# A change to a kernel

A Trainium2 kernel in Tile for eight cores. Each change is traced through the code before it is run; then its result is given, and at the end why.

## The inputs

From the reference program:

~~~python
kernel_name = 'mk_seq_preln_d1_jaxref_r4_0fe826'
_drawn_inputs = setup_float32
def setup_float32(seed: int=0):
    np.random.seed(seed)
    _w = jnp.asarray
    def _L0_attn_setup():
        import jax, jax.numpy as jnp
        import numpy as np
        N_HEADS = 16
        key = jax.random.key(0)
        ks = jax.random.split(key, 6)
        B, C, E = (2, 512, 256)
        s = 1.0 / np.sqrt(E)
        return {'x': jax.random.normal(ks[0], (B, C, E), jnp.float32), 'Wq': jax.random.normal(ks[1], (E, E), jnp.float32) * s, 'Wk': jax.random.normal(ks[2], (E, E), jnp.float32) * s, 'Wv': jax.random.normal(ks[3], (E, E), jnp.float32) * s, 'Wo': jax.random.normal(ks[4], (E, E), jnp.float32) * s, 'bo': jnp.zeros((E,), jnp.float32)}
    _L0_attn_in = _L0_attn_setup()
    def _L0_ffn_setup():
        import jax, jax.numpy as jnp
        import numpy as np
        BLOCK_SIZE = 32
        FP6_E2M3_MAX = 7.5
        def _build_fp6_e2m3_grid():
            vals = set()
            for bits in range(64):
                s = bits >> 5 & 1
                e = bits >> 3 & 3
                m = bits & 7
                v = m / 8.0 if e == 0 else (1.0 + m / 8.0) * 2.0 ** (e - 1)
                vals.add(-v if s else v)
            return np.array(sorted(vals), dtype=np.float32)
        _GRID = jnp.asarray(_build_fp6_e2m3_grid())
        def _nearest_on_grid(x, grid):
            idx = jnp.clip(jnp.searchsorted(grid, x), 0, grid.shape[0] - 1)
            idx_lo = jnp.maximum(idx - 1, 0)
            v_hi = grid[idx]
            v_lo = grid[idx_lo]
            return jnp.where(jnp.abs(x - v_lo) <= jnp.abs(x - v_hi), v_lo, v_hi)
        def _mx_quantize(t, eps=1e-30):
            rows, K = t.shape
            blocks = t.reshape(rows, K // BLOCK_SIZE, BLOCK_SIZE)
            scales = jnp.maximum(jnp.max(jnp.abs(blocks), axis=-1) / FP6_E2M3_MAX, eps)
            q = _nearest_on_grid(blocks / scales[..., None], _GRID)
            return (q, scales)
        key = jax.random.key(0)
        k1, k2, k3 = jax.random.split(key, 3)
        x = jax.random.normal(k1, (8, 2048, 256), dtype=jnp.float32)
        weight = jax.random.normal(k2, (256, 256), dtype=jnp.float32) * 0.02
        bias = jax.random.normal(k3, (256,), dtype=jnp.float32) * 0.02
        return {'x': x, 'weight': weight, 'bias': bias}
    _L0_ffn_in = _L0_ffn_setup()
    _d = {'L0_attn_x': _L0_attn_in['x'], 'L0_attn_Wq': _L0_attn_in['Wq'], 'L0_attn_Wk': _L0_attn_in['Wk'], 'L0_attn_Wv': _L0_attn_in['Wv'], 'L0_attn_Wo': _L0_attn_in['Wo'], 'L0_attn_bo': _L0_attn_in['bo'], 'L0_ffn_weight': _L0_ffn_in['weight'], 'L0_ffn_bias': _L0_ffn_in['bias']}
    _x0 = _d['L0_attn_x']
    _d['L0_attn_x'] = jax.random.normal(jax.random.fold_in(jax.random.key(0), 1), (4, 2048, 256), dtype=_x0.dtype)
    del _x0
    return _d
def setup_float32(seed=0):
    import zlib
    import numpy as np
    out = dict(_drawn_inputs(seed))
    spreads = {'L0_attn_bo': (0.0, 0.1)}
    factors = {'L0_ffn_bias': 2.938}
    for name, (base, spread) in spreads.items():
        noise = np.random.default_rng([zlib.crc32(name.encode()), seed]).standard_normal(out[name].shape)
        drawn = base * np.exp(spread * noise) if base else spread * noise
        out[name] = jnp.asarray(drawn.astype(out[name].dtype))
    for name, factor in factors.items():
        out[name] = (out[name] * factor).astype(out[name].dtype)
    return out
def setup_inputs():
    return {k: jnp.asarray(v).astype(jnp.bfloat16) for k, v in setup_float32(0).items()}
~~~

## The kernel

This version passes the check below. Lines that stand in the diff are not repeated here, as marked.

~~~python
from concourse import mybir
import concourse.bass as bass
from concourse.kernels.custom_comms.mesh import tile_mesh_allgather_device
A = mybir.AluOpType
F = mybir.dt.float32
B = mybir.dt.bfloat16
# ... lines 7 to 30 stand in the diff
    with (
# ... lines 32 to 62 stand in the diff
                                pattern=[[1, 64]], channel_multiplier=-1)
        fillreg = nc.gpsimd.snap(nc.gpsimd.partition_id() % 2 * 1065353216)
        nc.gpsimd.affine_select(out=mask[64:128], in_=mask[64:128], compare_op=A.not_equal, fill=fillreg, base=0,
# ... lines 66 to 88 stand in the diff
            cur = t[:].bitcast(F)
            for i in range(3):
                a = wp.tile([128, n], F, name=f"rs_a{n}")
                eng.tensor_tensor(a[:], cur, cur, op=A.mult)
                eng.tensor_tensor(a[:], a[:], vh[:], op=A.mult)
                eng.tensor_scalar(a[:], a[:], -0.5, 1.5, op0=A.mult, op1=A.add)
                eng.tensor_tensor(y, cur, a[:], op=A.mult)
                cur = y
# ... lines 97 to 151 stand in the diff
            sc = wp.tile([128, 8], F, name=tag + "sc")
            nc.vector.tensor_scalar(sc[:], bm[:], 1.0 / 7.5, 1e-30, op0=A.mult, op1=A.max)
            ri = wp.tile([128, 8], F, name=tag + "ri")
            nc.vector.reciprocal(ri[:], sc[:])
            t = wp.tile([128, 256], F, name=tag + "t")
            t3 = t[:].rearrange("p (b k) -> p b k", k=32)
            eng.tensor_tensor(t3, v3, ri[:].unsqueeze(2).broadcast_to([128, 8, 32]), op=A.mult)
            c = wp.tile([128, 256], F, name=tag + "c")
            nc.vector.tensor_single_scalar(c[:].bitcast(I), t[:].bitcast(I), 0x7F800000, op=A.bitwise_and)
            nc.vector.tensor_scalar(c[:], c[:], 1.0, 1.5 * 2.0**20, op0=A.max, op1=A.mult)
            u = wp.tile([128, 256], F, name=tag + "u")
            eng.tensor_tensor(u[:], t[:], c[:], op=A.add)
            eng.tensor_tensor(u[:], u[:], c[:], op=A.subtract)
# ... lines 165 to 252 stand in the diff
            bob = cp.tile([128, 256], F, name="bob")
# ... lines 254 to 310 stand in the diff
~~~

## The check

Each version is built for the chip and then run in the instruction-level simulator with its race detector on. The run must end, and the outputs must be finite and agree with the reference within bounds. A version can fail by a data race, a semaphore race, a deadlock, NaN or inf, wrong values, a read of memory that it has not written, or a refusal by the build. The simulator fills memory that was never written with NaN and refuses most reads of bytes that still belong to an earlier tile. Tile gives a tile its slot at its first write; tiles of one tag take their slots in the order in which the code first writes them, while other ready work may be reordered; a deadlock over slots is found when the kernel is built.

## Change 1, to the kernel above

~~~diff
--- before.py
+++ after.py
@@ -7,24 +7,18 @@
 I = mybir.dt.int32
 AF = mybir.ActivationFunctionType
 X = mybir.AxisListType.X
+ET = mybir.EngineType
 GROUPS = [list(range(8))]
 NT = 16
 EPS = 1e-5
 VW = 18
+CHUNKS = [[0, 1], [2, 3], [4, 5], [6], [7]]
+LAG = 2
 def input_shard_spec():
     return {"L0_attn_x": (("core_a", "core_b"), None, None)}
-def diag_units():
-    return [
-        [(0, 0, 512)],
-        [(1, 128, 384), (5, 384, 128)],
-        [(2, 128, 384), (6, 384, 128)],
-        [(3, 256, 256), (4, 256, 256)],
-    ]
 def kernel(tc, ins, outs):
     nc = tc.nc
     out = outs[0]
-    pid = nc.partition_id()
-    par = nc.snap(pid % 2) if hasattr(nc, "snap") else pid % 2
     x = ins["L0_attn_x"]
     wts = {n: ins["L0_attn_W" + n] for n in "qkvo"}
     wf, bo, bf = ins["L0_ffn_weight"], ins["L0_attn_bo"], ins["L0_ffn_bias"]
@@ -32,31 +26,42 @@
         tc.sbuf_pool(name="cst", bufs=1) as cp,
         tc.sbuf_pool(name="wk", bufs=2) as wp,
         tc.psum_pool(name="ps", bufs=1) as pp,
+        tc.manual_schedule(engines={ET.PE, ET.Activation}),
     ):
+        par = nc.sync.snap(nc.sync.partition_id() % 2)
         xall = cp.tile([128, NT, 256], B, name="xall")
         xv = x[0].rearrange("(t h r) e -> r h t e", h=2, r=64)
-        for half in range(2):
-            ts = slice(8 * half, 8 * half + 8)
-            nc.sync.dma_start(out=xall[0:64, ts, :], in_=xv[:, bass.ds(par, 1), ts, :])
-            nc.sync.dma_start(out=xall[64:128, ts, :], in_=xv[:, bass.ds(1 - par, 1), ts, :])
-        w = {}
-        for n in "qkvo":
-            w[n] = cp.tile([128, 2, 256], B, name="w" + n)
-            nc.scalar.dma_start(out=w[n][:], in_=wts[n].rearrange("(k p) n -> p k n", p=128))
-        wfs = cp.tile([128, 2, 256], B, name="wfs")
-        nc.scalar.dma_start(out=wfs[:], in_=wf.rearrange("(k p) n -> p k n", p=128))
-        bo1 = cp.tile([1, 256], B, name="bo1")
-        nc.scalar.dma_start(out=bo1[:], in_=bo[:].rearrange("(o n) -> o n", o=1))
-        bf1 = cp.tile([1, 256], B, name="bf1")
-        nc.scalar.dma_start(out=bf1[:], in_=bf[:].rearrange("(o n) -> o n", o=1))
         xq = cp.tile([128, 8, 256], B, name="xq")
         xqv = x[0].rearrange("(u b h r) e -> b r h u e", b=2, h=2, r=64)
+        w = {n: cp.tile([128, 2, 256], B, name="w" + n) for n in "qkvo"}
+        wfs = cp.tile([128, 2, 256], B, name="wfs")
+        def load_x(a, b):
+            nc.sync.dma_start(out=xall[0:64, a:b, :], in_=xv[:, bass.ds(par, 1), a:b, :])
+            nc.sync.dma_start(out=xall[64:128, a:b, :], in_=xv[:, bass.ds(1 - par, 1), a:b, :])
+        load_x(0, 4)
+        load_x(4, 8)
+        load_x(8, 16)
+        for n in "kqvo":
+            nc.scalar.dma_start(out=w[n][:], in_=wts[n].rearrange("(k p) n -> p k n", p=128))
+        nc.gpsimd.dma_start(out=wfs[:], in_=wf.rearrange("(k p) n -> p k n", p=128))
+        bo1 = cp.tile([1, 256], B, name="bo1")
+        nc.gpsimd.dma_start(out=bo1[:], in_=bo[:].rearrange("(o n) -> o n", o=1))
+        bf1 = cp.tile([1, 256], B, name="bf1")
+        nc.gpsimd.dma_start(out=bf1[:], in_=bf[:].rearrange("(o n) -> o n", o=1))
         for b in range(2):
             nc.sync.dma_start(out=xq[64 * b : 64 * b + 64, :, :], in_=xqv[b][:, bass.ds(par, 1), :, :])
         ident = cp.tile([128, 128], B, name="ident")
         nc.gpsimd.memset(ident[:], 0.0)
         nc.gpsimd.affine_select(out=ident[:], in_=ident[:], compare_op=A.not_equal, fill=1.0, base=0,
                                 pattern=[[-1, 128]], channel_multiplier=1)
+        pm = cp.tile([128, 2], F, name="pm")
+        it = cp.tile([128, 1], I, name="it")
+        nc.gpsimd.iota(it[:], pattern=[[0, 1]], base=0, channel_multiplier=1)
+        nc.vector.tensor_scalar(it[:], it[:], 4, 1, op0=A.logical_shift_right, op1=A.bitwise_and)
+        nc.vector.tensor_copy(pm[:, 1:2], it[:])
+        nc.vector.tensor_scalar(pm[:, 0:1], pm[:, 1:2], -1.0, 1.0, op0=A.mult, op1=A.add)
+        epsc = cp.tile([128, 1], F, name="epsc")
+        nc.vector.memset(epsc[:], EPS)
         mask = cp.tile([128, 64], B, name="mask")
         nc.gpsimd.memset(mask[:], 1.0)
         nc.gpsimd.affine_select(out=mask[0:64], in_=mask[0:64], compare_op=A.is_ge, fill=0.0, base=0,
@@ -66,23 +71,17 @@
                                 pattern=[[0, 64]], channel_multiplier=0)
         ones = cp.tile([1, 128], B, name="ones")
         nc.gpsimd.memset(ones[:], 1.0)
-        pm = cp.tile([128, 2], F, name="pm")
-        it = cp.tile([128, 1], I, name="it")
-        nc.gpsimd.iota(it[:], pattern=[[0, 1]], base=0, channel_multiplier=1)
-        nc.vector.tensor_scalar(it[:], it[:], 4, 1, op0=A.logical_shift_right, op1=A.bitwise_and)
-        nc.vector.tensor_copy(pm[:, 1:2], it[:])
-        nc.vector.tensor_scalar(pm[:, 0:1], pm[:, 1:2], -1.0, 1.0, op0=A.mult, op1=A.add)
         vaug = cp.tile([128, NT, 16, VW], B, name="vaug")
-        nc.gpsimd.memset(vaug[:, :, :, 16:18], 1.0)
-        NPH = 3
+        nc.gpsimd.memset(vaug[:, 0:4, :, 16:18], 1.0)
         phs = []
-        for i in range(NPH):
-            ph = cp.tile([128, 2, 4, 128], B, name=f"ph{i}")
-            nc.gpsimd.memset(ph[:, :, :, 0:64], 0.0)
+        for i in range(6):
+            ph = cp.tile([128, 2, 2, 2, 128], B, name=f"ph{i}")
+            nc.gpsimd.memset(ph[:, :, :, :, 0:64], 0.0)
             phs.append(ph)
+        nc.gpsimd.memset(vaug[:, 4:16, :, 16:18], 1.0)
         def rsqrt(eng, y, v, n):
             vh = wp.tile([128, n], F, name=f"rs_v{n}")
-            eng.tensor_scalar(vh[:], v, EPS, None, op0=A.add)
+            eng.tensor_scalar(vh[:], v, 1.0, EPS, op0=A.mult, op1=A.add)
             t = wp.tile([128, n], I, name=f"rs_t{n}")
             nc.vector.tensor_single_scalar(t[:], vh[:].bitcast(I), 1, op=A.logical_shift_right)
             nc.vector.tensor_scalar(t[:], t[:], -1.0, 1597463007.0, op0=A.mult, op1=A.add)
@@ -97,55 +96,82 @@
         xnT = cp.tile([128, 2, NT * 128], B, name="xnT")
         kT = cp.tile([128, 2, NT * 128], B, name="kT")
         qT = cp.tile([128, 2, 2, 1024], B, name="qT")
-        def stage_in(half):
-            t0 = 8 * half
-            st = wp.tile([128, 8, 6], F, name="st")
-            mv = wp.tile([128, 8, 2], F, name="mv")
-            for i in range(8):
+        xT4 = xnT[:].rearrange("p e (t r) -> p e t r", r=128)
+        def stage_in(g):
+            t0 = 4 * g
+            early = g == 0
+            st = wp.tile([128, 4, 6], F, name="st")
+            mv = wp.tile([128, 4, 2], F, name="mv")
+            for i in range(4):
                 nc.vector.bn_stats(st[:, i], xall[:, t0 + i])
                 nc.vector.bn_aggr(mv[:, i], st[:, i])
-            rs = wp.tile([128, 8], F, name="rs")
-            rsqrt(nc.vector, rs[:], mv[:, :, 1], 8)
-            xn = wp.tile([128, 8, 256], B, name="xn")
-            for i in range(8):
+            rs = wp.tile([128, 4], F, name="rs")
+            if early:
+                nc.scalar.activation(rs[:], mv[:, :, 1], AF.Sqrt, bias=epsc[:])
+                nc.vector.reciprocal(rs[:], rs[:])
+                dummy = wp.tile([128, 1], F, name="dummy")
+                nc.scalar.activation(dummy[:], epsc[:], AF.Exp)
+            else:
+                rsqrt(nc.gpsimd, rs[:], mv[:, :, 1], 4)
+            xn = wp.tile([128, 4, 256], B, name="xn")
+            for i in range(4):
                 nc.vector.tensor_scalar(xn[:, i], xall[:, t0 + i], mv[:, i, 0:1], rs[:, i : i + 1],
                                         op0=A.subtract, op1=A.mult)
-            for q4 in range(2):
-                ta = t0 + 4 * q4
-                tp = pp.tile([128, 2, 512], B, name="tp", tag="m", bufs=1)
-                for i in range(4):
+            if not early:
+                yield 2
+            tp = pp.tile([128, 2, 512], B, name="tp", tag="m", bufs=1)
+            for i in range(4):
+                for e in range(2):
+                    nc.tensor.transpose(tp[:, e, 128 * i : 128 * i + 128],
+                                        xn[:, i, 128 * e : 128 * e + 128], ident[:])
+            cs = slice(128 * t0, 128 * t0 + 512)
+            if early:
+                nc.vector.tensor_copy(xnT[:, 0, cs], tp[:, 0])
+                nc.scalar.copy(xnT[:, 1, cs], tp[:, 1])
+            else:
+                nc.vector.tensor_copy(xnT[:, :, cs], tp[:])
+            yield 1
+            if early:
+                ps2 = pp.tile([128, 2, 512], F, name="psk0", tag="s", bufs=3)
+            for m in range(2):
+                if early:
+                    ps = ps2[:, m]
+                else:
+                    ps = pp.tile([128, 512], F, name="psk", tag="m", bufs=1)[:]
+                for e in range(2):
+                    nc.tensor.matmul(ps, lhsT=w["k"][:, e, 128 * m : 128 * m + 128], rhs=xnT[:, e, cs],
+                                     start=e == 0, stop=e == 1)
+                if early:
+                    nc.scalar.copy(kT[:, m, cs], ps)
+                else:
+                    nc.vector.tensor_copy(kT[:, m, cs], ps)
+                yield 1
+            qs = slice(256 * g, 256 * g + 256)
+            psq = pp.tile([128, 2, 512] if early else [128, 2, 256], F, name="psq0" if early else "psq",
+                          tag="s" if early else "m", bufs=3 if early else 1)
+            for m in range(2):
+                for e in range(2):
+                    nc.tensor.matmul(psq[:, m, 0:256], lhsT=w["q"][:, e, 128 * m : 128 * m + 128],
+                                     rhs=xT4[:, e, t0 : t0 + 4, 0:64], start=e == 0, stop=e == 1)
+            for hp in range(2):
+                nc.vector.tensor_scalar(qT[:, hp, :, qs], psq[:, :, 0:256], pm[:, hp : hp + 1],
+                                        None, op0=A.mult)
+            yield 1
+            if early:
+                psv2 = pp.tile([128, 2, 512], F, name="psv0", tag="s", bufs=3)
+            for t2 in range(2):
+                if early:
+                    ps = psv2[:, t2].rearrange("p (t n) -> p t n", n=256)
+                else:
+                    ps = pp.tile([128, 2, 256], F, name="psv", tag="m", bufs=1)[:]
+                t = t0 + 2 * t2
+                for i in range(2):
                     for e in range(2):
-                        nc.tensor.transpose(tp[:, e, 128 * i : 128 * i + 128],
-                                            xn[:, 4 * q4 + i, 128 * e : 128 * e + 128], ident[:])
-                nc.vector.tensor_copy(xnT[:, :, 128 * ta : 128 * ta + 512], tp[:])
-            xT4 = xnT[:].rearrange("p e (t r) -> p e t r", r=128)
-            for m in range(2):
-                ps = pp.tile([128, 512], F, name="psq", tag="m", bufs=1)
-                for e in range(2):
-                    nc.tensor.matmul(ps[:], lhsT=w["q"][:, e, 128 * m : 128 * m + 128],
-                                     rhs=xT4[:, e, t0 : t0 + 8, 0:64], start=e == 0, stop=e == 1)
-                for hp in range(2):
-                    nc.vector.tensor_scalar(qT[:, hp, m, 512 * half : 512 * half + 512], ps[:], pm[:, hp : hp + 1],
-                                            None, op0=A.mult)
-            for m in range(2):
-                for n in range(2):
-                    ps = pp.tile([128, 512], F, name="psk", tag="m", bufs=1)
-                    cs = slice(128 * t0 + 512 * n, 128 * t0 + 512 * n + 512)
-                    for e in range(2):
-                        nc.tensor.matmul(ps[:], lhsT=w["k"][:, e, 128 * m : 128 * m + 128], rhs=xnT[:, e, cs],
-                                         start=e == 0, stop=e == 1)
-                    nc.vector.tensor_copy(kT[:, m, cs], ps[:])
-            for t2 in range(4):
-                ps = pp.tile([128, 2, 256], F, name="psv", tag="m", bufs=1)
-                for i in range(2):
-                    t = t0 + 2 * t2 + i
-                    for e in range(2):
-                        nc.tensor.matmul(ps[:, i], lhsT=xnT[:, e, 128 * t : 128 * t + 128], rhs=w["v"][:, e],
-                                         start=e == 0, stop=e == 1)
-                t = t0 + 2 * t2
-                nc.vector.tensor_copy(vaug[:, t : t + 2, :, 0:16],
-                                      ps[:].rearrange("p t (h d) -> p t h d", d=16))
-        def quantize(eng, v, vb, xd, tag):
+                        nc.tensor.matmul(ps[:, i], lhsT=xnT[:, e, 128 * (t + i) : 128 * (t + i) + 128],
+                                         rhs=w["v"][:, e], start=e == 0, stop=e == 1)
+                nc.vector.tensor_copy(vaug[:, t : t + 2, :, 0:16], ps.rearrange("p t (h d) -> p t h d", d=16))
+                yield 1
+        def quantize(eng, v, xd, tag):
             v3 = v.rearrange("p (b k) -> p b k", k=32)
             bm = wp.tile([128, 8], F, name=tag + "bm")
             nc.vector.tensor_reduce(bm[:], v3, axis=X, op=A.max, apply_absolute_value=True)
@@ -165,88 +191,23 @@
             eng.tensor_tensor(xd.rearrange("p (b k) -> p b k", k=32), u[:].rearrange("p (b k) -> p b k", k=32),
                               sc[:].unsqueeze(2).broadcast_to([128, 8, 32]), op=A.mult)
         wdT = cp.tile([128, 2, 256], B, name="wdT")
+        xres = cp.tile([128, 8, 256], F, name="xres")
+        bfb = cp.tile([128, 256], F, name="bfb")
         def stage_w():
+            wds = []
             for m in range(2):
                 wv = wp.tile([128, 256], F, name="wv")
                 nc.gpsimd.tensor_copy(wv[:], wfs[:, m])
                 wd = wp.tile([128, 256], B, name="wd")
-                quantize(nc.gpsimd, wv[:], None, wd[:], "qw")
+                quantize(nc.gpsimd, wv[:], wd[:], "qw")
+                wds.append(wd)
+            yield 4
+            for m in range(2):
                 tp = pp.tile([128, 2, 128], B, name="tpw", tag="m", bufs=1)
                 for e in range(2):
-                    nc.tensor.transpose(tp[:, e], wd[:, 128 * e : 128 * e + 128], ident[:])
+                    nc.tensor.transpose(tp[:, e], wds[m][:, 128 * e : 128 * e + 128], ident[:])
                 nc.vector.tensor_copy(wdT[:, :, 128 * m : 128 * m + 128], tp[:])
-        cnt = [0]
-        def attention(c, ctxs):
-            for g in range(4):
-                m, hp = g // 2, g % 2
-                heads = [8 * m + 2 * s + hp for s in range(4)]
-                ctx = pp.tile([128, 4, 4, 17], F, name="ctx", tag="ctx", bufs=1)
-                units = [[(t, 0, 512)] for t in range(8 * c)]
-                units += [[(8 * c + t, o, n) for t, o, n in u] for u in diag_units()]
-                units.append(None)
-                first = True
-                todo = []
-                for u in units:
-                    for pr in range(2):
-                        todo.append((u, pr))
-                total = {}
-                for idx, (u, pr) in enumerate(todo):
-                    S = pp.tile([128, 2, 512], F, name="S", tag="s", bufs=3)
-                    if u is None:
-                        segs = [(8 * c + t, 64 * t, 64) for t in (1, 3, 5, 7)]
-                    else:
-                        segs = u
-                    for j in range(2):
-                        s = 2 * pr + j
-                        col = 0
-                        for t, o, n in segs:
-                            nc.tensor.matmul(
-                                S[:, j, col : col + n],
-                                lhsT=kT[32 * s : 32 * s + 32, m, 128 * t : 128 * t + 128],
-                                rhs=qT[32 * s : 32 * s + 32, hp, m, 512 * c + o : 512 * c + o + n],
-                                start=True, stop=True, skip_group_check=True)
-                            col += n
-                    if u is None:
-                        P = phs[cnt[0] % NPH]
-                        cnt[0] += 1
-                        nc.scalar.activation(P[:, :, :, 64:128],
-                                             S[:, :, 0:256].rearrange("p h (t k) -> p h t k", k=64),
-                                             AF.Exp, scale=1.0 / 16.0)
-                        pv = P[:, :, :, 64:128].rearrange("p h t k -> p (h t) k")
-                        nc.gpsimd.tensor_tensor(pv, pv, mask[:].unsqueeze(1).broadcast_to([128, 8, 64]), op=A.mult)
-                        parts = [(8 * c + t, t // 2, (lambda j, i=i, P=P: P[:, j, i, :]))
-                                 for i, t in enumerate((1, 3, 5, 7))]
-                    else:
-                        P = wp.tile([128, 2, 512], B, name="P", bufs=4)
-                        nc.scalar.activation(P[:], S[:], AF.Exp, scale=1.0 / 16.0)
-                        parts = []
-                        col = 0
-                        for t, o, n in segs:
-                            tl = t - 8 * c
-                            if tl >= 0 and tl % 2 == 0:
-                                pv = P[:, :, col : col + 64]
-                                nc.gpsimd.tensor_tensor(pv, pv, mask[:].unsqueeze(1).broadcast_to([128, 2, 64]),
-                                                        op=A.mult)
-                            for k in range(n // 128):
-                                parts.append((t, o // 128 + k,
-                                              (lambda j, cc=col + 128 * k, P=P: P[:, j, cc : cc + 128])))
-                            col += n
-                    for j in range(2):
-                        s = 2 * pr + j
-                        h = heads[s]
-                        for pi, (t, qt, f) in enumerate(parts):
-                            nc.tensor.matmul(ctx[:, qt, s, :], lhsT=f(j), rhs=vaug[:, t, h, 0:17],
-                                             start=first, stop=idx == len(todo) - 1, skip_group_check=True)
-                            first = False
-                ri = wp.tile([128, 4, 4], F, name="ri")
-                nc.vector.reciprocal(ri[:], ctx[:, :, :, 16])
-                cv = ctxs[:].rearrange("p q (m s r d) -> p q m r s d", m=2, s=4, r=2)[:, :, m, hp]
-                for qt in range(4):
-                    nc.vector.tensor_tensor(cv[:, qt], ctx[:, qt, :, 0:16],
-                                            ri[:, qt].unsqueeze(2).broadcast_to([128, 4, 16]), op=A.mult)
-        xres = cp.tile([128, 8, 256], F, name="xres")
-        bfb = cp.tile([128, 256], F, name="bfb")
-        def stage_bias():
+                yield 1
             ps = pp.tile([128, 2, 256], F, name="psb", tag="m", bufs=1)
             nc.tensor.matmul(ps[:, 0], lhsT=ones[:], rhs=bo1[:], start=True, stop=True)
             nc.tensor.matmul(ps[:, 1], lhsT=ones[:], rhs=bf1[:], start=True, stop=True)
@@ -254,57 +215,205 @@
             nc.vector.tensor_copy(bob[:], ps[:, 0])
             nc.vector.tensor_copy(bfb[:], ps[:, 1])
             nc.gpsimd.tensor_tensor(xres[:], xq[:], bob[:].unsqueeze(1).broadcast_to([128, 8, 256]), op=A.add)
+            yield 1
         every = cp.tile([128, 8, 8, 256], B, name="every")
         ov = out.rearrange("n (u b h r) e -> u b r n h e", u=8, b=2, h=2, r=64)
-        def post(c, ctxs):
-            for qt in range(4):
-                u = 4 * c + qt
-                tp = pp.tile([128, 2, 128], B, name="tpc", tag="m", bufs=1)
-                for e in range(2):
-                    nc.tensor.transpose(tp[:, e], ctxs[:, qt, 128 * e : 128 * e + 128], ident[:])
-                cT = wp.tile([128, 2, 128], B, name="cT")
-                nc.vector.tensor_copy(cT[:], tp[:])
-                ps = pp.tile([128, 256], F, name="pso", tag="m", bufs=1)
-                for e in range(2):
-                    nc.tensor.matmul(ps[:], lhsT=cT[:, e], rhs=w["o"][:, e], start=e == 0, stop=e == 1)
-                x1 = wp.tile([128, 256], F, name="x1")
-                nc.vector.tensor_tensor(x1[:], ps[:], xres[:, u], op=A.add)
-                st = wp.tile([128, 6], F, name="st2")
-                mv = wp.tile([128, 2], F, name="mv2")
-                nc.vector.bn_stats(st[:], x1[:])
-                nc.vector.bn_aggr(mv[:], st[:])
-                rs = wp.tile([128, 1], F, name="rs2")
-                rsqrt(nc.vector, rs[:], mv[:, 1:2], 1)
-                xn = wp.tile([128, 256], F, name="xn2")
-                nc.vector.tensor_scalar(xn[:], x1[:], mv[:, 0:1], rs[:], op0=A.subtract, op1=A.mult)
-                x1b = wp.tile([128, 256], F, name="x1b")
-                nc.gpsimd.tensor_tensor(x1b[:], x1[:], bfb[:], op=A.add)
-                xd = wp.tile([128, 256], B, name="xd")
-                quantize(nc.vector, xn[:], None, xd[:], "qx")
-                tp = pp.tile([128, 2, 128], B, name="tpx", tag="m", bufs=1)
-                for e in range(2):
-                    nc.tensor.transpose(tp[:, e], xd[:, 128 * e : 128 * e + 128], ident[:])
-                xT = wp.tile([128, 2, 128], B, name="xT")
-                nc.vector.tensor_copy(xT[:], tp[:])
-                ps = pp.tile([128, 256], F, name="psf", tag="m", bufs=1)
-                for e in range(2):
-                    nc.tensor.matmul(ps[:], lhsT=xT[:, e], rhs=wdT[:, e], start=e == 0, stop=e == 1)
-                mine = wp.tile([128, 256], B, name="mine")
-                nc.vector.tensor_tensor(mine[:], ps[:], x1b[:], op=A.add)
-                tile_mesh_allgather_device(tc, every[:, u], mine[:], repeat="R p f -> S p R f") \
-                    if False else tile_mesh_allgather_device(tc, every[:, u], mine[:], "R p f -> S p R f",
-                                                             replica_groups=GROUPS)
-                for b in range(2):
-                    for h in range(2):
-                        nc.sync.dma_start(out=ov[u, b][:, :, h, :],
-                                          in_=every[64 * b : 64 * b + 64, u].rearrange("r (n h) e -> r n h e", h=2)[:, :, h, :])
-        stage_in(0)
-        ctxa = cp.tile([128, 4, 256], B, name="ctxa")
-        ctxb = cp.tile([128, 4, 256], B, name="ctxb")
-        attention(0, ctxa)
-        stage_in(1)
-        stage_w()
-        stage_bias()
-        post(0, ctxa)
-        attention(1, ctxb)
-        post(1, ctxb)
+        ctxs = [cp.tile([128, 256], B, name=f"ctxs{i}") for i in range(8)]
+        def post(u, tail):
+            eng = nc.vector if tail else nc.gpsimd
+            tp = pp.tile([128, 2, 128], B, name="tpc", tag="m", bufs=1)
+            for e in range(2):
+                nc.tensor.transpose(tp[:, e], ctxs[u][:, 128 * e : 128 * e + 128], ident[:])
+            cT = wp.tile([128, 2, 128], B, name="cT")
+            nc.vector.tensor_copy(cT[:], tp[:])
+            yield 1
+            ps = pp.tile([128, 256], F, name="pso", tag="m", bufs=1)
+            for e in range(2):
+                nc.tensor.matmul(ps[:], lhsT=cT[:, e], rhs=w["o"][:, e], start=e == 0, stop=e == 1)
+            x1 = wp.tile([128, 256], F, name="x1")
+            nc.vector.tensor_tensor(x1[:], ps[:], xres[:, u], op=A.add)
+            st = wp.tile([128, 6], F, name="st2")
+            mv = wp.tile([128, 2], F, name="mv2")
+            nc.vector.bn_stats(st[:], x1[:])
+            nc.vector.bn_aggr(mv[:], st[:])
+            rs = wp.tile([128, 1], F, name="rs2")
+            if tail:
+                nc.scalar.activation(rs[:], mv[:, 1:2], AF.Sqrt, bias=epsc[:])
+                nc.vector.reciprocal(rs[:], rs[:])
+            else:
+                rsqrt(nc.gpsimd, rs[:], mv[:, 1:2], 1)
+            xn = wp.tile([128, 256], F, name="xn2")
+            nc.vector.tensor_scalar(xn[:], x1[:], mv[:, 0:1], rs[:], op0=A.subtract, op1=A.mult)
+            x1b = wp.tile([128, 256], F, name="x1b")
+            nc.gpsimd.tensor_tensor(x1b[:], x1[:], bfb[:], op=A.add)
+            xd = wp.tile([128, 256], B, name="xd")
+            quantize(eng, xn[:], xd[:], "qx")
+            yield 6
+            tp = pp.tile([128, 2, 128], B, name="tpx", tag="m", bufs=1)
+            for e in range(2):
+                nc.tensor.transpose(tp[:, e], xd[:, 128 * e : 128 * e + 128], ident[:])
+            xT = wp.tile([128, 2, 128], B, name="xT")
+            nc.vector.tensor_copy(xT[:], tp[:])
+            yield 1
+            ps = pp.tile([128, 256], F, name="psf", tag="m", bufs=1)
+            for e in range(2):
+                nc.tensor.matmul(ps[:], lhsT=xT[:, e], rhs=wdT[:, e], start=e == 0, stop=e == 1)
+            mine = wp.tile([128, 256], B, name="mine")
+            nc.vector.tensor_tensor(mine[:], ps[:], x1b[:], op=A.add)
+            tile_mesh_allgather_device(tc, every[:, u], mine[:], "R p f -> S p R f", replica_groups=GROUPS)
+            for b in range(2):
+                for h in range(2):
+                    eng = nc.sync if (b == 0 or not tail) else nc.scalar
+                    eng.dma_start(out=ov[u, b][:, :, h, :],
+                                  in_=every[64 * b : 64 * b + 64, u].rearrange("r (n h) e -> r n h e", h=2)[:, :, h, :])
+            yield 1
+        rounds = []
+        for c, qts in enumerate(CHUNKS):
+            for m in range(2):
+                rs = []
+                full = []
+                for t in range(2 * qts[-1] + 1):
+                    f = min(q for q in qts if 2 * q >= t)
+                    full.append([t, f, qts[-1] + 1 - f])
+                banks, cur, used = [], [], 0
+                for seg in sorted(full, key=lambda s: -s[2] if len(qts) > 1 else -s[0]):
+                    if used + seg[2] > 4:
+                        banks.append(cur)
+                        cur, used = [], 0
+                    cur.append(tuple(seg))
+                    used += seg[2]
+                banks.append(cur)
+                H = dict(c=c, m=m, kind="half", qts=qts)
+                Fs = [dict(c=c, m=m, kind="full", qts=qts, segs=b, hp=hp) for hp in range(2) for b in banks]
+                rs = [H] + Fs if c == len(CHUNKS) - 1 else Fs[:-1] + [H] + Fs[-1:]
+                rs[0]["first"] = True
+                rs[-1]["last"] = True
+                rounds += rs
+        phc = [0]
+        def emit_S(rd):
+            c, m, qts = rd["c"], rd["m"], rd["qts"]
+            rd["S"] = [pp.tile([128, 2, 512], F, name="S", tag="s", bufs=3) for _ in range(2)]
+            mm = []
+            if rd["kind"] == "half":
+                nq = len(qts)
+                for hp in range(2):
+                    for i, q in enumerate(qts):
+                        mm.append((hp, 2 * q + 1, (hp * nq + i) * 64, 128 * q + 64, 64))
+                rd["cols"] = 2 * nq * 64
+            else:
+                col = 0
+                for t, f, n in rd["segs"]:
+                    mm.append((rd["hp"], t, col, 128 * f, 128 * n))
+                    col += 128 * n
+                rd["cols"] = col
+            for hp, t, col, q0, n in mm:
+                for s in range(4):
+                    nc.tensor.matmul(
+                        rd["S"][s // 2][:, s % 2, col : col + n],
+                        lhsT=kT[32 * s : 32 * s + 32, m, 128 * t : 128 * t + 128],
+                        rhs=qT[32 * s : 32 * s + 32, hp, m, q0 : q0 + n],
+                        start=True, stop=True, skip_group_check=True)
+        def emit_exp(rd):
+            qts = rd["qts"]
+            nq = len(qts)
+            rd["P"] = []
+            for pr in range(2):
+                S = rd["S"][pr]
+                if rd["kind"] == "half":
+                    P = phs[phc[0] % len(phs)]
+                    phc[0] += 1
+                    v = P[:, :, :, 0:nq, 64:128]
+                    nc.scalar.activation(v, S[:, :, 0 : rd["cols"]].rearrange("p s (h q k) -> p s h q k", h=2, q=nq),
+                                         AF.Exp, scale=1.0 / 16.0)
+                    for s in range(2):
+                        pv = P[:, s, :, 0:nq, 64:128]
+                        nc.vector.tensor_tensor(
+                            pv, pv, mask[:].unsqueeze(1).unsqueeze(1).broadcast_to([128, 2, nq, 64]), op=A.mult)
+                else:
+                    P = wp.tile([128, 2, 512], B, name="P", bufs=7)
+                    nc.scalar.activation(P[:, :, 0 : rd["cols"]], S[:, :, 0 : rd["cols"]], AF.Exp, scale=1.0 / 16.0)
+                    col = 0
+                    for t, f, n in rd["segs"]:
+                        if t == 2 * f:
+                            pv = P[:, :, col : col + 64]
+                            nc.gpsimd.tensor_tensor(pv, pv, mask[:].unsqueeze(1).broadcast_to([128, 2, 64]),
+                                                    op=A.mult)
+                        col += 128 * n
+                rd["P"].append(P)
+        ctx_of = {}
+        def emit_PV(rd):
+            c, m, qts = rd["c"], rd["m"], rd["qts"]
+            nq = len(qts)
+            first = rd.get("first", False)
+            if first:
+                ctx_of[0] = pp.tile([128, nq, 8, 17], F, name="ctx", tag="ctx", bufs=1)
+            ctx = ctx_of[0]
+            todo = []
+            for s in range(4):
+                P = rd["P"][s // 2]
+                if rd["kind"] == "half":
+                    for hp in range(2):
+                        for i, q in enumerate(qts):
+                            todo.append((i, 2 * s + hp, 2 * q + 1, P[:, s % 2, hp, i, :]))
+                else:
+                    col = 0
+                    for t, f, n in rd["segs"]:
+                        for k in range(n):
+                            todo.append((f - qts[0] + k, 2 * s + rd["hp"], t, P[:, s % 2, col : col + 128]))
+                            col += 128
+            last = rd.get("last", False)
+            for i, hh, t, lhsT in todo:
+                nc.tensor.matmul(ctx[:, i, hh, :], lhsT=lhsT, rhs=vaug[:, t, 8 * m + hh, 0:17],
+                                 start=first, stop=last, skip_group_check=True)
+                first = False
+            if last:
+                ri = wp.tile([128, nq, 8], F, name="ri")
+                nc.vector.reciprocal(ri[:], ctx[:, :, :, 16])
+                for i, q in enumerate(qts):
+                    nc.vector.tensor_tensor(
+                        ctxs[q][:, 128 * m : 128 * m + 128].rearrange("p (h d) -> p h d", d=16), ctx[:, i, :, 0:16],
+                        ri[:, i].unsqueeze(2).broadcast_to([128, 8, 16]), op=A.mult)
+                if m == 1:
+                    for q in qts:
+                        bg.append([post(q, c == len(CHUNKS) - 1), 0])
+        bg = []
+        def run_bg(r, steps):
+            while steps:
+                for item in bg:
+                    if item[1] <= r:
+                        try:
+                            item[1] = r + next(item[0])
+                        except StopIteration:
+                            bg.remove(item)
+                        steps -= 1
+                        break
+                else:
+                    return
+        for _ in stage_in(0):
+            pass
+        stages = {g: [stage_in(g), 0] for g in (1, 2, 3)}
+        bg.append(stages[1])
+        cur = 0
+        for r, rd in enumerate(rounds):
+            if rd["c"] != cur:
+                cur = rd["c"]
+                need = stages.get(cur)
+                if need in bg:
+                    for _ in need[0]:
+                        pass
+                    bg.remove(need)
+                if cur + 1 in stages:
+                    bg.append(stages[cur + 1])
+                if cur == 1:
+                    bg.append([stage_w(), 0])
+            emit_S(rd)
+            emit_exp(rd)
+            if r >= LAG:
+                emit_PV(rounds[r - LAG])
+            run_bg(r, 2)
+        for rd in rounds[-LAG:]:
+            emit_PV(rd)
+        r = len(rounds)
+        while bg:
+            run_bg(r, 1)
+            r += 1
~~~

### Trace

1. The hunks, in order.
 - Header: `CHUNKS`, `LAG = 2` added; `diag_units` and the all-engine `par` go.
 - Setup: `manual_schedule` for PE and Activation; `par` from `nc.sync`; loads of `xall` split three ways; `wfs`, `bo1`, `bf1` loaded on the gpsimd queue; `epsc` added; `pm`, `it` moved up.
 - `phs` becomes six tiles `[128, 2, 2, 2, 128]`; `rsqrt` gets a two-op first line.
 - `stage_in` becomes a generator over four groups, using tags `m` and, early, `s`.
 - `stage_w` becomes a generator, with the old `stage_bias` as its tail: it writes `wdT`, `bob`, `bfb`, `xres`.
 - `post` becomes a generator per query tile.
 - `rounds`, `emit_S`, `emit_exp`, `emit_PV` replace `attention`; `run_bg` interleaves the generators.

2. PSUM space. Tag `m`: the largest tile, `[128, 512]` F or `[128, 2, 512]` B, is 2048 bytes, one bank. Tag `s`: 4096 bytes times 3 is six banks. Tag `ctx`: 2\*8\*17\*4 = 1088 bytes, padded to one bank. Eight banks in all, exactly the PSUM.

3. Setup operands. `par` is used only in `nc.sync.dma_start` lines, so a value taken on that engine suffices. `it` is written by `iota` before the shift reads it, and `epsc` by `memset` before `stage_in(0)` reads it as a bias.

4. Round contents. For `[0, 1]`, t runs 0 to 2: (0, f=0, n=2), (1, f=1, n=1), (2, f=1, n=1), total 4, one bank. So `Fs` has 2 entries and `Fs[:-1] + [H] + Fs[-1:]` has 3; two values of m give rounds 0 to 5. For `[2, 3]`, t 0 to 4 have n=2 and t 5, 6 have n=1: packed 2+2, 2+2, 2+1+1, three banks, so 7 rounds per m, 6 to 19. For `[7]`, 15 segments with n=1 pack 4, 4, 4, 3, so 9 rounds per m. No bank passes 512 columns.

5. Masking. A segment is masked when `t == 2 * f`, on its first 64 columns; t=2q+1 goes through the half path at `128 * q + 64`. The old code masked the same blocks. The zero columns 0:64 of `phs` are never overwritten, since `v` covers 64:128. Values agree.

6. Does `ctx` accumulate correctly with a single `start=first`? The Trainium skill's PSUM page states that first_mm clears the bits of the whole bank over the written quadrants, and a later matmul overwrites where the bit is clear. Every `ctx[:, i, hh, :]` lies in one bank and uses 128 partitions, so one clear suffices. No fault.

7. Do the row tiles share a bank? `rd["S"][s // 2][:, s % 2, ...]` gives each s its own 2 KiB bank of a 4 KiB slot. The slot is reused only after the exp has read it.

8. Can PE and ACT in written order deadlock over `s` or `P`? Round r writes two S tiles with three slots; the second tile of round r+1 needs the first exp of round r, which is written earlier on ACT. `P` has 7 slots; at exp(r) the tiles of r, r-1, r-2 make 6, and `emit_PV(rounds[r-3])` precedes `emit_S(r)`. No cycle there.

9. Who writes `xres`, `bfb` and `wdT` before `post` reads them? In the old version `stage_bias()` stood before `post(0, ctxa)`. Now the order comes only from `run_bg`, so its trips need to be run.
 - r=0 to 5: `bg` holds `stages[1]`; its `yield 2` and later `yield 1` lines leave it unfinished at r=6.
 - r=6: `rd["c"]` becomes 1. `stages[1]` is drained and removed. `stages[2]` is appended, then `[stage_w(), 0]`. `run_bg(6, 2)`: `stages[2]` reaches `yield 2`, due 8; `stage_w` quantizes and reaches `yield 4`, due 10.
 - r=7: `emit_PV(rounds[5])`, last of m=1, appends `post(0)` and `post(1)`. `run_bg(7, 2)`: `stages[2]` (8) and `stage_w` (10) are not due; `post(0)` does its `tpc` step, due 8; `post(1)` likewise, due 8.
 - r=8: the first step goes to `stages[2]`, due 9. The second scan finds 9 > 8 for it and 10 > 8 for `stage_w`, then `post(0)` at 8. It emits the `pso` matmuls and `nc.vector.tensor_tensor(x1[:], ps[:], xres[:, u], op=A.add)`.

10. Has any earlier line written `xres` by then? Its only printed writer is `nc.gpsimd.tensor_tensor(xres[:], xq[:], bob[:]..., op=A.add)` at the end of `stage_w`. Continuing:
 - r=9: `stages[2]`, then `post(1)` in its second step, reading `xres[:, 1]`.
 - r=10: `stages[2]`, then `stage_w` for m=0 of `wdT`.
 - r=11: `stages[2]`, then `stage_w` for m=1.
 - r=12: `stages[2]`, then `stage_w` emits the bias matmuls, `bob`, `bfb` and `xres`.

 So the reads at r=8 and r=9 are written four and three rounds before the only write. Dependencies are drawn from the order of the code, so the reader has no producer to wait for, and the later write would at most wait for the reader.

11. Does the same step read another unwritten tile? `nc.gpsimd.tensor_tensor(x1b[:], x1[:], bfb[:], op=A.add)` also sits before `yield 6`, and `bfb` is written at r=12 too. `wdT` is read in the last step of `post(0)`, at r=15 or later (due 14, then another yield), after its r=10 and r=11 writes; that one closes.

12. Could the priority of the list rescue it? `stage_w` stands ahead of the posts in `bg`, but the test `item[1] <= r` skips it until round 10, because of its `yield 4` at r=6. Nothing in `post` checks that `stage_w` has ended, and only `stages[...]` items are drained by force.

13. Remaining places. `post` items of one chunk share `wp` tags with two buffers; with two posts per chunk and 14 or more rounds to the next pair, slots rotate. `P[:, s, :, 0:nq, 64:128]` for the vector multiply has three free dimensions, within the 3-D pattern of `tensor_tensor`. The gpsimd `rsqrt` and `quantize` calls touch only SBUF.

14. Weighing. The certain fault is that `post(0)` reads `xres[:, 0]` and `bfb` before any instruction has written them, because `stage_w` sleeps to round 10 while the post reaches its second step at round 8. It follows from Python order, so no schedule avoids it. Since a tile gets its slot at first write, the read hits a tile without one, or bytes holding NaN fill. The forecast is a read of memory never written; NaN downstream is the secondary form.

Verdict before the run: it reads memory that it has not written, or goes out of bounds (chance of passing: 4 in 100).

### Result

The version read memory that it had not written, or went out of bounds.

~~~text
concourse.bass_interp.WorkerFailure: Worker process crashed during simulation: 1 (exit code 1), 2 (exit code 1), 3 (exit code 1), 4 (exit code 1), 5 (exit code 1), 6 (exit code 1), 7 (exit code 1), 8 (exit code 1)
Worker 1 raised RuntimeError: Attempt to read data for sbuf tensor xres_175 (id: 32) accessed memory that's uninitialized
(The other workers' errors are in this exception's `raised`, and on stderr.)
~~~

## Trying a fix

Steps 9 to 11 found this: Worker 1's uninitialized "xres_175" is `xres`, read by `post(0)` in round 8 but written in round 12; `bfb` shares the slip. Both writes must precede the posts. Queuing `stage_w` beside `stages[1]` supplies that without a stall or a forced drain.

~~~diff
--- before.py
+++ after.py
@@ -394,4 +394,5 @@
         stages = {g: [stage_in(g), 0] for g in (1, 2, 3)}
         bg.append(stages[1])
+        bg.append([stage_w(), 0])
         cur = 0
         for r, rd in enumerate(rounds):
@@ -405,6 +406,4 @@
                 if cur + 1 in stages:
                     bg.append(stages[cur + 1])
-                if cur == 1:
-                    bg.append([stage_w(), 0])
             emit_S(rd)
             emit_exp(rd)
~~~

`stage_w` now quantizes at r=0, transposes at r=4 and r=5, and writes `bob`, `bfb` and `xres` at r=6, where it stands ahead of `stages[2]`. The first posts join at r=7. No tile or PSUM bank is added. PE meets the weight transposes earlier, but their producers need nothing from later rounds. The remaining risk is a second fault in the collectives or the tail, which the early crash would have hidden. Chance of passing: 85 in 100.

The patched version passed the check.

By the code, `xres` and `bfb` are now written in round 6, before `post(0)` is queued in round 7, and the pass agrees with that; the patch is a cure, though not run on a chip. "must precede the posts" asks too much: only the second step of `post` reads them. "without a stall" is unproven: PE now meets the weight transposes at rounds 4 and 5, behind `quantize`. The patch moves most of `stage_w` from chunk 1 into chunk 0; only its last writing step, in round 6, still falls in chunk 1.

## Why change 1 failed

The deciding rule is that dependencies are drawn from the order in which the code emits accesses: a read can wait only for a write emitted before it. The old kernel was protected because `stage_bias()` stood before `post(0, ctxa)`. A chip would be harmed too (not run): the add would take whatever bytes SBUF held, with no producer to wait for.

The trace in hindsight. Steps 9 and 10 decided it. One count in step 13 is wrong: chunks `[6]` and `[7]` queue one post each, not two; its conclusion about the slots is not weakened by that. The second unwritten read, that of `bfb` in step 11, is real by the code, though the message does not show it; the patched version has neither, since both tensors are written at round 6. The result settles step 14's open alternative: the simulator reported an uninitialized access, not NaN carried downstream.

To carry over. When straight-line stages become generators run by a due-round scheduler, run the scheduler by hand and confirm that every read of a tile, here of `xres` and `bfb`, is emitted after the write that it needs.
